# A change to a kernel

A Trainium2 kernel in Tile. Each change is traced through the code before it is run; then its result is given, and at the end why.

## The inputs

From the reference program:

~~~python
kernel_name = 'mk_cond_resid_d1_seqx_r4_1c5ae6'
~~~

The reference program's inputs, by name, type and shape:

~~~text
x: float32 [128, 64, 256]
cond_1024: float32 [128, 256]
L0_cond_w_q: float32 [256, 256]
L0_cond_b_q: float32 [256]
L0_cond_w_k: float32 [256, 256]
L0_cond_b_k: float32 [256]
L0_cond_w_v: float32 [256, 256]
L0_cond_b_v: float32 [256]
L0_cond_w_o: float32 [256, 256]
L0_cond_b_o: float32 [256]
L0_cond_w_f1: float32 [256, 1024]
L0_cond_b_f1: float32 [1024]
L0_cond_w_f2: float32 [1024, 256]
L0_cond_b_f2: float32 [256]
L0_cond_w_ada: float32 [256, 1536]
L0_cond_b_ada: float32 [1536]
~~~

## The kernel

This version passes the check below. Parts that the changes do not touch are left out, as marked.

~~~python
import collections
import heapq
import math
from contextlib import ExitStack
import concourse.bass as bass
import concourse.tile as tile
from concourse import mybir
from concourse.masks import make_identity
from concourse._compat import with_exitstack
F32 = mybir.dt.float32
AF = mybir.ActivationFunctionType
ALU = mybir.AluOpType
AX = mybir.AxisListType
MAXT = 0.9999899864196777
A = math.atanh(MAXT)
# ... lines 16 to 18 left out
SCL = 2.0**-16
RSCL = 2.0**-8
# ... lines 21 to 31 left out
        self.ap, self.tag, self.bufs, self.space = ap, tag, bufs, space
        self.psum = space == "psum"
# ... lines 34 to 38 left out
class Plan:
# ... lines 40 to 42 left out
        self.key = 0
        self.hold = {}
        self.span_, self.share = 2.6, 0.65
        self.filler, self.fill, self.fill_tag = None, (0.0, 0.0), (None, 0)
        self.open = None
    def tile(self, pool, shape, tag, name, bufs, dtype=F32, space="sbuf"):
        ap = pool.tile(shape, dtype, tag=tag, name=name, bufs=bufs)
        b = Buf(ap, tag, bufs, space)
        self.byname[ap.tensor.name] = b
        t = self.tags.setdefault(tag, [])
        b.seq = len(t)
        t.append(b)
        return ap
# ... lines 56 to 68 left out
    def add(self, ways, ins, outs, reserve=(), nbytes=0):
# ... lines 70 to 79 left out
        op.ways, op.eng, op.key, op.nbytes = ways, ways[0][0], (self.key, len(self.ops)), nbytes
        op.deps, op.bufs, op.n, op.fn = set(), [], len(self.ops), None
        seen = set()
        for ap, write in [(a, False) for a in ins] + [(a, True) for a in outs]:
# ... lines 84 to 105 left out
    def group(self, eng, reserve=()):
        plan = self
        class G:
            def __enter__(self):
                plan.open = [eng, [], 0.0, [], [], 0.0]
            def __exit__(self, *a):
                e, fns, occ, ins, outs, lat = plan.open
                plan.open = None
                plan.add([(e, lambda: [f() for f in fns], occ, lat, False)], ins, outs, reserve)
        return G()
    def run(self):
# ... lines 117 to 146 left out
        now, done, dma = 0.0, 0, 0.0
        recent = collections.deque()
        order = []
        def room(o):
# ... lines 151 to 159 left out
        while done < len(ops):
            progress = False
            for e in engines:
# ... lines 163 to 188 left out
                if pick is None:
                    tag, bufs = self.fill_tag
# ... lines 191 to 235 left out
                if o.nbytes:
                    dma = max(dma, now + 2.2) + o.nbytes / 250e3
# ... lines 238 to 259 left out
            while events and events[0][0] <= now + 1e-9:
                _, _, kind, o = heapq.heappop(events)
# ... lines 262 to 288 left out
    def _dve(self, fn, n, rate, ins, lock, more=0.0):
        return ("DVE", fn, 0.068 + n / rate + more, 0.115, lock and not self._ps(*ins))
    def _pool(self, fn, occ):
        return ("POOL", fn, occ, 0.11, True)
    def _act_way(self, fn, n, more=0.0):
        return ("ACT", fn, 0.095 + n / 1240.0 + more, 0.13, False)
    def ts(self, out, in0, s1, s2=None, op0=ALU.mult, op1=None, eng="DVE"):
        n = self._n(out)
        ptr = [s for s in (s1, s2) if not isinstance(s, (int, float, type(None)))]
        kw = {} if op1 is None else {"op1": op1}
        ways = []
        for e in eng.split("/"):
            if e == "DVE":
                rate = 960.0 if self._ps(in0, out) else 1330.0
                fn = lambda: self.nc.vector.tensor_scalar(out, in0, s1, s2, op0, **kw)
                ways.append(self._dve(fn, n, rate, [in0, out], True, 0.025 * len(ptr) * (n > 64)))
            elif e == "POOL":
                if op1 is None:
                    fn = lambda: self.nc.gpsimd.tensor_scalar(out, in0, s1, 1.0, op0, ALU.mult)
                else:
                    fn = lambda: self.nc.gpsimd.tensor_scalar(out, in0, s1, s2, op0, op1)
                ways.append(self._pool(fn, 0.16 + n / 700.0))
            else:
                assert op0 == ALU.mult and op1 in (None, ALU.add)
                if op1 is None:
                    fn2 = lambda: self.nc.scalar.activation(out, in0, AF.Copy, scale=s1)
                else:
                    fn2 = lambda: self.nc.scalar.activation(out, in0, AF.Identity, scale=s1, bias=s2)
                ways.append(self._act_way(fn2, n, 0.08 * len(ptr)))
        self.add(ways, [in0] + ptr, [out])
    def tt(self, out, a, b, op, eng="DVE"):
        n = self._n(out)
        ways = []
        for e in eng.split("/"):
            if e == "DVE":
                fn = lambda: self.nc.vector.tensor_tensor(out, a, b, op)
                ways.append(self._dve(fn, n, 960.0, [a, b], True))
            else:
                fn2 = lambda: self.nc.gpsimd.tensor_tensor(out, a, b, op)
                ways.append(self._pool(fn2, 0.1 + n / 465.0))
        self.add(ways, [a, b], [out])
    def stt(self, out, a, s, b, op0, op1, accum=None):
        n = self._n(out)
        ptr = [] if isinstance(s, (int, float)) else [s]
        fn = lambda: self.nc.vector.scalar_tensor_tensor(
            out, a, s, b, op0, op1, **({} if accum is None else {"accum_out": accum})
        )
        more = 0.05 * len(ptr) * (n > 64) + (0.0 if accum is None else 0.07)
        self.add(
            [self._dve(fn, n, 960.0, [a, b], True, more)], [a, b] + ptr, [out] + ([] if accum is None else [accum])
        )
# ... lines 340 to 342 left out
    def reduce(self, out, a):
        fn = lambda: self.nc.vector.tensor_reduce(out, a, AX.X, ALU.add)
        self.add([self._dve(fn, self._n(a), 960.0, [a], False)], [a], [out])
    def copy(self, out, a, eng="DVE"):
        n = self._n(out)
        ways = []
        for e in eng.split("/"):
            if e == "DVE":
                rate = 960.0 if self._ps(a) else 1330.0
                ways.append(self._dve(lambda: self.nc.vector.tensor_copy(out, a), n, rate, [a], True))
            else:
                ways.append(self._act_way(lambda: self.nc.scalar.activation(out, a, AF.Copy), n))
        self.add(ways, [a], [out])
    def bn(self, out, a):
        self.add([self._dve(lambda: self.nc.vector.bn_stats(out, a), self._n(a), 960.0, [a], False)], [a], [out])
    def act(self, out, a, func, scale=1.0, bias=None, accum=None):
        n = self._n(out)
        ptr = [s for s in (scale, bias) if s is not None and not isinstance(s, (int, float))]
        kw = {}
        if bias is not None:
            kw["bias"] = bias
        if accum is not None:
            kw["accum_out"] = accum
        fn = lambda: self.nc.scalar.activation(out, a, func, scale=scale, **kw)
        more = 0.05 * len(ptr) + (0.11 if accum is not None else 0.0)
# ... lines 368 to 374 stand in the diff
        self.add([("PE", lambda: self.nc.tensor.transpose(out, a, ident), 0.112, 0.2, False)], [a, ident], [out])
    def dmas(self, pairs, nbytes):
        fn = lambda: [self.nc.sync.dma_start(out=o, in_=i) for o, i in pairs]
        self.add([("SP", fn, 0.5 * len(pairs), 0.0, False)], [i for _, i in pairs], [o for o, _ in pairs], nbytes=nbytes)
    def dma(self, out, in_, nbytes, after=None):
        fn = lambda: self.nc.sync.dma_start(out=out, in_=in_)
        self.add([("SP", fn, 0.5, 0.0, False)], [in_], [out], nbytes=nbytes)
        if after is not None:
            self.ops[-1].deps.add(after)
        return self.ops[-1]
@with_exitstack
def kernel_body(
    ctx: ExitStack,
# ... lines 388 to 397 left out
    b_o: bass.AP,
    w_f1: bass.AP,
    b_f1: bass.AP,
    w_f2: bass.AP,
    b_f2: bass.AP,
    w_ada: bass.AP,
    b_ada: bass.AP,
    out: bass.AP,
):
    nc = tc.nc
    P = 128
    B, S, D = x.shape
    H = 16
    HD = D // H
# ... lines 412 to 421 stand in the diff
    sm = ctx.enter_context(tc.tile_pool(name="sm", bufs=2))
    dr = ctx.enter_context(tc.tile_pool(name="dr", bufs=1, space=bass.MemoryType.DRAM))
    ps = ctx.enter_context(tc.tile_pool(name="ps", bufs=4, space=bass.MemoryType.PSUM))
    pl = Plan(nc, tc)
    def T(shape, tag, name, bufs=2):
        return pl.tile(wk, shape, tag, name, bufs)
    def C(shape, name):
        return pl.tile(const, shape, name, name, 1)
# ... lines 430 to 438 stand in the diff
    ones = C([P, 1], "ones")
    nc.vector.memset(ones, 1.0)
    onesP = C([P, P], "onesP")
    nc.vector.memset(onesP, 1.0)
    first = C([P, P], "first")
    nc.vector.memset(first, 0.0)
    nc.vector.memset(first[0:1, :], 1.0)
    par = C([P, 2], "par")
# ... lines 447 to 485 stand in the diff
        sm_, df, sv = sc("sm"), sc("df"), sc("sv")
        pl.tt(sm_, st[:, :, 1], st[:, :, 4], ALU.add)
        pl.tt(df, st[:, :, 1], st[:, :, 4], ALU.subtract)
        pl.tt(sv, st[:, :, 2], st[:, :, 5], ALU.add)
        s2 = sc("s2")
        pl.tt(s2, sm_, sm_, ALU.mult)
        pl.tt(df, df, df, ALU.mult)
        pl.stt(sv, df, D / 4.0, sv, ALU.mult, ALU.add)
        pl.stt(vv, s2, D / 4.0, sv, ALU.mult, ALU.add)
        m, rn = sc("m"), sc("rn")
        pl.ts(m, vv, EPS2, SCL, ALU.max, ALU.mult)
        rsqrt_core(rn, m, tag + "rn", room)
        nn, l1, l2, c, mm_, z = sc("nn"), sc("l1"), sc("l2"), sc("c"), sc("mm"), sc("z")
        pl.stt(nn, m, RSCL / SCL, rn, ALU.mult, ALU.mult)
        pl.ts(mm_, m, 1.0 / SCL, SMALL * SMALL, ALU.mult, ALU.min)
        pl.ts(nn, nn, MAXT, None, ALU.min)
        pl.ts(z, mm_, 1.0 / 11, None, ALU.mult)
        pl.act(l1, nn, AF.Ln, scale=1.0, bias=ones)
        pl.act(l2, nn, AF.Ln, scale=-1.0, bias=ones)
        for k in range(4, 0, -1):
            pl.stt(z, z, 1.0 / (2 * k + 1), mm_, ALU.add, ALU.mult)
        pl.tt(l1, l1, l2, ALU.subtract)
        pl.stt(l1, l1, 0.5 * RSCL, rn, ALU.mult, ALU.mult)
        pl.stt(z, z, 1.0, l1, ALU.add, ALU.subtract)
        pl.stt(z, nn, SMALL, z, ALU.is_lt, ALU.mult)
        pl.tt(c, z, l1, ALU.add)
        q, rq = sc("q"), sc("rq")
        pl.tt(q, c, c, ALU.mult)
        pl.stt(q, q, 1.0 / D, sv, ALU.mult, ALU.mult)
        pl.ts(q, q, LN_EPS, None, ALU.add)
# ... lines 516 to 526 stand in the diff
        pl.tt(m, m, p2, ALU.mult)
        pl.ts(m, m, TANH_M, None, ALU.min)
        a_, b_ = TANH_A, TANH_B
        k, d = sc("k"), sc("d")
        pl.stt(k, m, a_[1] / a_[0], m, ALU.add, ALU.mult)
        pl.stt(d, m, b_[1] / b_[0], m, ALU.add, ALU.mult)
        for c in a_[2:6]:
            pl.stt(k, k, c / a_[0], m, ALU.add, ALU.mult)
        pl.stt(d, d, b_[2] / b_[0], m, ALU.add, ALU.mult)
        pl.ts(d, d, b_[3] / b_[0], b_[0] / a_[0], ALU.add, ALU.mult)
        rd = sc("rd")
        pl.recip(rd, d)
        pl.stt(k, k, a_[6] / a_[0], rd, ALU.add, ALU.mult)
        pl.tt(k, k, f, ALU.mult)
        pl.stt(k, r[:, 1, :], RSCL, k, ALU.mult, ALU.min)
        y2, xy = sc("y2"), sc("xy")
        pl.tt(y2, k, k, ALU.mult)
        pl.tt(y2, y2, p2, ALU.mult)
        pl.tt(xy, k, xpd, ALU.mult)
        t1, den = sc("t1"), sc("den")
        pl.stt(t1, xy, 2.0, y2, ALU.mult, ALU.add)
        pl.tt(den, x2, y2, ALU.mult)
        pl.stt(den, xy, 2.0, den, ALU.mult, ALU.add)
        pl.ts(den, den, 1.0, EPS, ALU.add, ALU.max)
        rq = sc("rq")
        pl.recip(rq, den)
        a, b = sc("a", 2), sc("b", 2)
        pl.stt(a, t1, 1.0, rq, ALU.add, ALU.mult)
        pl.stt(b, x2, 1.0, k, ALU.subtract, ALU.mult)
        pl.stt(b, b, -1.0, rq, ALU.mult, ALU.mult)
        return a, b
# ... lines 558 to 568 stand in the diff
    pl.dma(bada[0], b_ada[0:512].partition_broadcast(P), 256 * KB)
# ... lines 570 to 576 stand in the diff
    cols = [slice(k * D, (k + 1) * D) for k in range(3)]
    pl.dmas([(wqkv[:, :, c], w.rearrange("(c p) f -> p c f", p=P)) for c, w in zip(cols, (w_q, w_k, w_v))], 768 * KB)
    pl.dmas([(bqkv[:, c], b.partition_broadcast(P)) for c, b in zip(cols, (b_q, b_k, b_v))], 384 * KB)
    for c in range(2):
        behind.append(pl.dma(wada[1][c], w_ada[c * P : (c + 1) * P, 512 : 6 * D], 512 * KB))
    for n in (1, 2):
        behind.append(pl.dma(bada[n], b_ada[n * 512 : (n + 1) * 512].partition_broadcast(P), 256 * KB))
    condT = T([P, 2, B], "kT", "condT", 1)
    cps = bank("cps")
    with pl.group("PE"):
        for c in range(2):
            pl.tr(cps[:, c * B : (c + 1) * B], cond_sb[:, c * P : (c + 1) * P], ident)
    pl.copy(condT.rearrange("p c b -> p (c b)"), cps[:, : 2 * B])
    parts = {}
    for k0, nk in ((0, 2), (2, 1), (3, 2), (5, 1)):
        parts[k0] = pl.tile(dr, [B, nk * D], f"ada_d{k0}", f"ada_d{k0}", 1)
    for n in range(3):
        aps = bank(f"aps{n}")
        with pl.group("PE"):
            for c in range(2):
                w = wada[0][c] if n == 0 else wada[1][c][:, (n - 1) * 512 : n * 512]
                pl.mm(aps, condT[:, c, :], w, c == 0, c == 1)
        for h in range(2):
            k = 2 * n + h
            part = slice(h * D, (h + 1) * D)
            one = 1.0 if k in (1, 4) else 0.0
            pl.stt(ada[n][:, part], aps[:, part], one, bada[n][:, part], ALU.add, ALU.add)
            if k in (1, 2, 4, 5):
                k0 = k - 1 if k in (1, 4) else k
                lo = max(0, k0 - 2 * n) * D
                if k in (1, 2, 5):
                    wrote = pl.dma(parts[k0], ada[n][:, lo : (h + 1) * D], (k - k0 + 1) * 128 * KB)
                else:
                    pl.dma(parts[3][:, 0:D], ada[1][:, D : 2 * D], 128 * KB)
# ... lines 611 to 624 stand in the diff
            )
        for j in range(NJ // 2):
            tw = bank(f"tw{j}")
            with pl.group("PE"):
                for k in range(2):
                    for c in range(2):
                        jj = 2 * j + k
                        pl.tr(
                            tw[:, k * D + c * P : k * D + (c + 1) * P],
                            w1[2 * c + jj // 4][:, jj % 4 * P : (jj % 4 + 1) * P], ident,
                        )
            pl.copy(wt[j][:, :, D : 2 * D], tw.rearrange("p (k d) -> p k d", k=2), eng="ACT/DVE")
        b1r = [T([P, P], "jx", f"b1r{j}", 2) for j in range(NJ)]
        for c in range(3):
            wp_ = bank(f"wmp{c}")
            for j in range(NJ):
                r = wt[j // 2][:, j % 2, :]
                if c < 2:
                    pl.mm(wp_, r[:, D + c * P : D + (c + 1) * P], r, j == 0, j == NJ - 1)
                else:
                    pl.ts(b1r[j], onesP, b1[:, j : j + 1], None, ALU.mult)
                    pl.mm(wp_, b1r[j], r, j == 0, j == NJ - 1)
            if c < 2:
                pl.copy(wm[:, c, :], wp_, eng="ACT/DVE")
            else:
                pl.copy(bm[:, 0:D], wp_[:, 0:D], eng="ACT/DVE")
                pl.ts(bm[:, D : 2 * D], wp_[:, D : 2 * D], 2.0, None, ALU.mult, eng="ACT/DVE")
        b1sq, bbp = small([P, 1], "b1sq", 1), bank("bbp")
        pl.stt(small([P, NJ], "b1j", 1), b1, 1.0, b1, ALU.mult, ALU.mult, accum=b1sq)
        pl.mm(bbp[:, 0:1], onesP, b1sq, True, True)
        pl.copy(bb, bbp[:, 0:1])
    def rows(dst, i0, n, k0, nk):
        for a in range(2):
            part = parts[k0]
            src = bass.AP(part.tensor, part.offset + (2 * i0 + a) * nk * D, [[0, S], [2 * nk * D, n], [1, nk * D]])
            op = pl.dma(dst[a * S : (a + 1) * S], src, S * n * nk * D * 4)
            if i0 == 2 and a == 1 and rows.last is None:
                rows.last = op
# ... lines 663 to 686 stand in the diff
            for c in range(2):
                for t in range(4):
# ... lines 689 to 695 stand in the diff
            j1 = T([P, D], "ja", f"j1{tag}{t}", 1)
            pl.act(j1, w[:, t, :], AF.Square, accum=w2c[:, t : t + 1])
            j2 = T([P, D], "ja", f"j2{tag}{t}", 1)
# ... lines 699 to 736 stand in the diff
        tq5 = tq.rearrange("p (a t f s) -> p a t f s", a=2, t=2, f=2)
        with pl.group("PE", [kT, qx]):
            for a in range(2):
                for t in range(2):
                    for f in range(2):
                        c0 = a * 256 + f * P
                        pl.tr(tq5[:, a, t, f, :], u[:, t, c0 : c0 + P], ident)
        for e in range(2):
            pl.act(
                qx.rearrange("p t f e s -> p (t f) e s")[:, :, e, :],
                tq5[:, 0].rearrange("p t f s -> p (t f) s"), AF.Copy, scale=par[:, e : e + 1],
            )
        pl.copy(kT.rearrange("p t f s -> p (t f s)"), tq[:, 512:1024], eng="DVE/ACT")
        pt = T([P, 4, 2, 2, 2, S], "pt", f"pt{tag}", 1)
        sc = [dbl(f"sc{tag}{k}").rearrange("p (r t f n) -> p r t f n", r=2, t=2, f=2) for k in range(2)]
        with pl.group("PE", [pt]):
            for t in range(2):
                for f in range(2):
                    for b in range(2):
                        for rg in range(4):
                            rows_ = slice(32 * rg, 32 * rg + 32)
                            toks = slice(S * b, S * b + S)
                            pl.mm(sc[rg // 2][toks, rg % 2, t, f], kT[rows_, t, f, toks], qx[rows_, t, f, :, toks], True, True)
# ... lines 760 to 766 stand in the diff
        avh = av.rearrange("p (b x) -> p b x", b=2)[:, :, : 16 * (HD + 1)].rearrange("p b (t h e) -> p b t h e", t=2, h=8)
        with pl.group("PE", [z]):
            for t in range(2):
                for h in range(8):
                    rg, e = h // 2, h % 2
                    for f in range(2):
                        for b in range(2):
                            toks = slice(S * b, S * b + S)
                            f_ = f ^ b
                            pl.mm(
                                avh[S * f_ : S * f_ + S, b, t, h, :], pt[toks, rg, t, f_, e, :], ve[toks, t, 8 * f_ + h, :],
                                True, True,
                            )
        rd = small([P, 2, 2, 8, 1], "rd")
        for b in range(2):
            pl.recip(rd[:, b], avh[:, b, :, :, HD : HD + 1])
            pl.tt(z[:, :, b], avh[:, b, :, :, 0:HD], rd[:, b].to_broadcast([P, 2, 8, HD]), ALU.mult)
        zT = T([P, 2, 2, 2, S], "zT", f"zT{tag}", 1)
        tz = bank(f"tz{tag}").rearrange("p (x f s) -> p x f s", x=4, f=2)
        zf = z.rearrange("p t b h d -> p (t b) (h d)")
        with pl.group("PE", [zT]):
            for k in range(4):
                pl.tr(tz[:, k].rearrange("p f s -> p (f s)"), zf[:, k, :], ident)
        for f in range(2):
            pl.copy(zT[:, f].rearrange("p t b s -> p (t b) s"), tz[:, :, f, :], eng="ACT/DVE")
# ... lines 792 to 888 stand in the diff
            pl.bn(st[:, i - i0, :], tile_of(i))
        norm_scalars(st, "n1", i1 - i0, *(t[:, i0:i1] for t in (s_all, o_all, x2_all)), BATCH)
    def passing(i):
        if i % 2 == 0:
# ... lines 893 to 916 stand in the diff
_INS = ["x", "cond_1024"] + [
    "L0_cond_" + n
    for n in (
        "w_q b_q w_k b_k w_v b_v w_o b_o w_f1 b_f1 w_f2 b_f2 w_ada b_ada".split()
    )
]
def kernel(**inputs):
    import numpy as _np
    import concourse.bacc as _bacc
    import concourse.tile as _tile
    from concourse import mybir as _mybir
    from concourse.bass_utils import run_bass_kernel_spmd as _run
    nc = _bacc.Bacc("TRN2", target_bir_lowering=False, num_devices=1)
    arrays, args = {}, []
    for name in _INS:
        a = _np.ascontiguousarray(inputs[name])
        arrays[f"in_{name}_dram"] = a
        args.append(
            nc.dram_tensor(
                f"in_{name}_dram", a.shape, _mybir.dt.from_np(a.dtype), kind="ExternalInput"
            ).ap()
        )
    shape = tuple(inputs["x"].shape)
    args.append(nc.dram_tensor("out_0_dram", shape, _mybir.dt.float32, kind="ExternalOutput").ap())
# ... lines 941 to 944 left out
~~~

## The check

Each version is built for the chip and then run in the instruction-level simulator with its race detector on. The run must end, and the outputs must be finite and agree with the reference within bounds. A version can fail by a data race, a semaphore race, a deadlock, NaN or inf, wrong values, a read of memory that it has not written, or a refusal by the build. The simulator fills memory that was never written with NaN and refuses most reads of bytes that still belong to an earlier tile. Tile gives a tile its slot at its first write; tiles of one tag take their slots in the order in which the code first writes them, while other ready work may be reordered; a deadlock over slots is found when the kernel is built.

## Change 1, to the kernel above

~~~diff
--- before.py
+++ after.py
@@ -368,7 +368,12 @@
         self.add([self._act_way(fn, n, more)], [a] + ptr, [out] + ([] if accum is None else [accum]))
     def mm(self, out, lhsT, rhs, start, stop):
         n, k = self._n(rhs), lhsT.shape[0]
-        occ = 2 * max(n / 1200.0 + 0.002, 0.11) if k == 128 else 0.031 if k == 64 else 0.0356
+        if k == 128:
+            occ = 2 * max(n / 1200.0 + 0.002, 0.11)
+        elif k == 64:
+            occ = 0.031
+        else:
+            occ = 0.0356 if n < 256 else n / 800.0
         fn = lambda: self.nc.tensor.matmul(out, lhsT=lhsT, rhs=rhs, start=start, stop=stop)
         self.add([("PE", fn, occ, 0.2, False)], [lhsT, rhs], [out])
     def tr(self, out, a, ident):
@@ -412,10 +417,11 @@
     FF = w_f1.shape[1]
     NJ = FF // P
     NT = B * S // P
-    G = 4
-    NG = NT // G
+    G = 8
+    NQ = NT // 4
+    GROUPS = [[0]] + [[q, q + 1] for q in range(1, NQ - 1, 2)] + [[NQ - 1]]
     R = _beta(HD / 2, 0.5) / _beta(D / 2, 0.5)
-    assert S == 64 and D == 256 and NT % G == 0 and G % 4 == 0
+    assert S == 64 and D == 256 and NQ % 2 == 0
     assert math.sqrt(H) / R < 1.0
     const = ctx.enter_context(tc.tile_pool(name="const", bufs=1))
     wk = ctx.enter_context(tc.tile_pool(name="wk", bufs=2))
@@ -430,9 +436,9 @@
     def small(shape, tag, bufs=2):
         return pl.tile(sm, shape, tag, tag, bufs)
     def bank(name):
-        return pl.tile(ps, [P, 512], "bank", name, 4, space="psum")
+        return pl.tile(ps, [P, 512], "bank", name, 2, space="psum")
     def dbl(name):
-        return pl.tile(ps, [P, 1024], "dbl", name, 2, space="psum")
+        return pl.tile(ps, [P, 1024], "dbl", name, 3, space="psum")
     nc.scalar.preload_act_table_set("natural_log_exp_and_others")
     ident = C([P, P], "ident")
     make_identity(nc, ident)
@@ -447,39 +453,42 @@
     nc.vector.tensor_reduce(
         par, ident.rearrange("p (g e s) -> p e g s", e=2, s=HD), AX.XY, ALU.add
     )
+    GC = A * RSCL
     ves = [C([P, 2, H, HD + 1], f"ve{k}") for k in range(2)]
     for v in ves:
-        nc.vector.memset(v, R)
+        nc.vector.memset(v, R / GC)
     x_t = x.rearrange("(i a) s d -> (a s) i d", a=2)
     out_t = out.rearrange("(i a) s d -> (a s) i d", a=2)
     KB = 1024
     xs = {}
-    def load_x(g):
-        t = T([P, G, D], "x", f"x{g}", 2)
-        for h in range(G // 4):
-            i0 = g * G + 4 * h
-            pl.dma(t[:, 4 * h : 4 * h + 4, :], x_t[:, i0 : i0 + 4, :], 512 * KB, rows.last if g else None)
-        xs[g] = t
+    def load_x(q):
+        xs[q] = T([P, 4, D], "x", f"x{q}", 4)
+        pl.dma(xs[q], x_t[:, 4 * q : 4 * q + 4, :], 512 * KB, rows.last if q else None)
     def rsqrt_core(o, ss, tag, room=0):
-        shape = list(ss.shape)
-        room = [P, max(shape[1], room)] if len(shape) == 2 else shape
-        e = small(room, tag + "e", 2)[:, : shape[1]]
+        n = ss.shape[-1]
+        room = list(ss.shape[:-1]) + [max(n, room)]
+        e = small(room, tag + "e", 2)[..., :n]
         pl.act(e, ss, AF.Ln)
         pl.act(e, e, AF.Exp, scale=-0.5)
-        t = small(room, tag + "t", 2)[:, : shape[1]]
+        t = small(room, tag + "t", 2)[..., :n]
         pl.tt(t, e, ss, ALU.mult)
         pl.stt(t, t, -0.5, e, ALU.mult, ALU.mult)
         pl.stt(o, t, 1.5, e, ALU.add, ALU.mult)
-    def rsqrt_scaled(ss, tag):
-        shape = list(ss.shape)
-        m = small(shape, tag + "m", 2)
+    def rsqrt_scaled(ss, tag, room=0):
+        n = ss.shape[-1]
+        shape = list(ss.shape[:-1]) + [max(n, room)]
+        m = small(shape, tag + "m", 2)[..., :n]
         pl.ts(m, ss, EPS2, SCL, ALU.max, ALU.mult)
-        o = small(shape, tag + "o", 2)
-        rsqrt_core(o, m, tag)
+        o = small(shape, tag + "o", 2)[..., :n]
+        rsqrt_core(o, m, tag, room)
         return o
-    def clip_factor(o, ss, tag):
+    def clip_factor(o, ss, tag, inv=None):
         r = rsqrt_scaled(ss, tag)
         pl.ts(o, r, A * RSCL, 1.0, ALU.mult, ALU.min)
+        if inv is not None:
+            t = small(list(ss.shape), tag + "i")
+            pl.stt(t, ss, RSCL / A, r, ALU.mult, ALU.mult)
+            pl.ts(inv, t, 1.0, None, ALU.max)
     def norm_scalars(st, tag, n, s, o, vv, room=0):
         def sc(k, bufs=1):
             return small([P, max(n, room)], tag + k, bufs)[:, :n]
@@ -516,11 +525,12 @@
         rsqrt_core(rq, q, tag + "rq", room)
         pl.tt(s, c, rq, ALU.mult)
         pl.stt(o, sm_, -0.5, s, ALU.mult, ALU.mult)
-    def mobius_scalars(x2, wp, xpd, tag):
+    def mobius_scalars(x2, wp, xpd, tag, n):
         def sc(k, bufs=1):
-            return small([P, G], tag + k, bufs)
-        p2 = wp[:, 1, :]
-        r = rsqrt_scaled(wp, tag + "r")
+            return small([P, G], tag + k, bufs)[:, :n]
+        wp = wp[:, :, :n]
+        x2, xpd, p2 = x2[:, :n], xpd[:, :n], wp[:, 1, :]
+        r = rsqrt_scaled(wp, tag + "r", G)
         f, m = sc("f"), sc("m")
         pl.ts(f, r[:, 0, :], A * RSCL, 1.0, ALU.mult, ALU.min)
         pl.tt(m, f, f, ALU.mult)
@@ -558,11 +568,15 @@
     cond_sb = T([P, D], "z", "cond_sb", 1)
     pl.dma(cond_sb, cond, 128 * KB)
     wada, bada, ada, behind = [], [], [], []
-    for n, w in ((0, 512), (1, 1024)):
-        wada.append([T([P, w], "yTm" if n else "hT", f"wada{n}{c}", 2 if n else NJ + 1) for c in range(2)])
-    for n in range(3):
-        bada.append(T([P, 512], "hT", f"bada{n}", NJ + 1))
-        ada.append(T([P, 512], "hT", f"ada{n}", NJ + 1))
+    def pair_of(name, tag, bufs):
+        t = T([P, 2, 512], tag, name, bufs)
+        return [t[:, 0, :], t[:, 1, :]]
+    wada.append(pair_of("wada0", "x1", 6))
+    wada.append([T([P, 1024], "yTm", f"wada1{c}", 2) for c in range(2)])
+    bada += pair_of("bada0", "x1", 6)
+    (ada0, ada1), (bada_, ada_) = pair_of("ada0", "x1", 6), pair_of("bada2", "x1", 6)
+    bada.append(bada_)
+    ada += [ada0, ada1, ada_]
     for c in range(2):
         pl.dma(wada[0][c], w_ada[c * P : (c + 1) * P, 0:512], 256 * KB)
     load_x(0)
@@ -570,7 +584,7 @@
     wqkv = C([P, 2, 3 * D], "wqkv")
     bqkv = C([P, 3 * D], "bqkv")
     wo = C([P, 2, D], "wo")
-    bo = C([P, D], "bo")
+    bo = C([P, 2 * D], "bo")
     b1 = C([P, NJ], "b1")
     b2 = C([P, D], "b2")
     wm, bm, bb = C([P, 2, 2 * D], "wm"), C([P, 2 * D], "bm"), C([P, 1], "bb")
@@ -611,14 +625,15 @@
                     pl.dma(parts[3][:, D : 2 * D], ada[2][:, 0:D], 128 * KB)
     def load_rest():
         pl.dma(wo, w_o.rearrange("(c p) f -> p c f", p=P), 256 * KB, wrote)
-        pl.dma(bo, b_o.partition_broadcast(P), 128 * KB, wrote)
+        for t in range(2):
+            pl.dma(bo[:, t * D : (t + 1) * D], b_o.partition_broadcast(P), 128 * KB, wrote)
         pl.dma(b1, b_f1.rearrange("(j p) -> p j", p=P), 4 * KB, wrote)
         w1 = []
         for k in range(4):
-            w1.append(T([P, 512], "hT", f"w1_{k}", NJ + 1))
+            w1.append(T([P, 512], "f" if k < 2 else "gm", f"w1_{k}", 2))
             pl.dma(w1[k], w_f1[k // 2 * P : (k // 2 + 1) * P, k % 2 * 512 : (k % 2 + 1) * 512], 256 * KB, wrote)
         pl.dma(b2, b_f2.partition_broadcast(P), 128 * KB, wrote)
-        wt = [T([P, 2, 2 * D], "wt", f"wt{j}", NJ // 2) for j in range(NJ // 2)]
+        wt = [T([P, 2, 2 * D], "p2", f"wt{j}", 4) for j in range(NJ // 2)]
         for j in range(NJ // 2):
             pl.dma(
                 wt[j][:, :, 0:D], w_f2[2 * j * P : (2 * j + 2) * P].rearrange("(j p) f -> p j f", p=P), 256 * KB, wrote
@@ -663,24 +678,24 @@
                 for o in behind:
                     o.deps.add(op)
     rows.last = None
-    def modulated(src, l0, i0, s, o, k0, tag):
-        y = T([P, 4, D], "y" + tag[0], f"y{tag}", 1)
+    def modulated(src, i0, s, o, k0, tag):
+        y = T([P, 4, D], "y" + tag[0], f"y{tag}", 2)
         nss = small([P, 4], "nss" + tag[0])
         for t in range(4):
-            pl.ts(y[:, t, :], src[:, l0 + t, :], s[:, t : t + 1], o[:, t : t + 1], ALU.mult, ALU.add, eng="ACT/DVE")
+            pl.ts(y[:, t, :], src[:, t, :], s[:, t : t + 1], o[:, t : t + 1], ALU.mult, ALU.add, eng="ACT/DVE")
         for h in range(2):
             hs_ = slice(2 * h, 2 * h + 2)
             md = T([P, 2, 2 * D], "md" + tag[0], f"md{tag}{h}", 2)
             rows(md, i0 + 2 * h, 2, k0, 2)
             pl.tt(y[:, hs_, :], y[:, hs_, :], md[:, :, D : 2 * D], ALU.mult)
-            pl.tt(y[:, hs_, :], y[:, hs_, :], md[:, :, 0:D], ALU.add, eng="DVE/POOL" if i0 < G else "POOL")
+            pl.tt(y[:, hs_, :], y[:, hs_, :], md[:, :, 0:D], ALU.add, eng="DVE/POOL" if i0 < 4 else "POOL")
         for t in range(4):
             j = T([P, D], "ja", f"jy{tag}{t}", 1)
             pl.act(j, y[:, t, :], AF.Square, accum=nss[:, t : t + 1])
-        f = small([P, 4], "fy" + tag[0])
-        clip_factor(f, nss, "cf" + tag[0])
-        return y, f
-    def transposed(y, tag):
+        f, inv = small([P, 4], "fy" + tag[0]), small([P, 4], "fi" + tag[0])
+        clip_factor(f, nss, "cf" + tag[0], inv)
+        return y, f, inv
+    def transposed(y, inv, tag):
         yT = T([P, 2, 512], "yT" + tag[0], f"yT{tag}", 2)
         tp = dbl(f"tp{tag}")
         with pl.group("PE", [yT]):
@@ -689,7 +704,13 @@
                     pl.tr(tp[:, c * 512 + t * P : c * 512 + (t + 1) * P], y[:, t, c * P : (c + 1) * P], ident)
         for c in range(2):
             pl.copy(yT[:, c, :], tp[:, c * 512 : (c + 1) * 512], eng="ACT/DVE")
-        return yT
+        rT = T([P, 4, P], "rT" + tag[0], f"rT{tag}", 2)
+        rp = bank(f"rp{tag}")
+        with pl.group("PE", [rT]):
+            for t in range(4):
+                pl.tr(rp[:, t * P : (t + 1) * P], inv[:, t : t + 1].to_broadcast([P, P]), ident)
+        pl.copy(rT.rearrange("p t s -> p (t s)"), rp, eng="ACT/DVE")
+        return yT, rT
     def gated(w, gt, p, x_row, w2c, p2c, xpc, tag):
         pl.tt(p, w, gt, ALU.mult)
         for t in range(2):
@@ -699,38 +720,53 @@
             pl.act(j2, p[:, t, :], AF.Square, accum=p2c[:, t : t + 1])
             j3 = T([P, D], "jd", f"j3{tag}{t}", 1)
             pl.stt(j3, x_row[:, t, :], 1.0, p[:, t, :], ALU.mult, ALU.mult, accum=xpc[:, t : t + 1])
-    def attention_pair(l, i0, t0, yT, fy, x_g, x1, wp, xpd):
+    def attention_pair(i0, t0, yT, rT, rq, x_q, x1, w2c, p2c, xpc):
         tag = f"a{i0}"
-        u = T([P, 2, 3 * D], "u", f"u{tag}", 2)
-        for t in range(2):
-            qk = dbl(f"qkv{tag}{t}")
-            cols = slice((t0 + t) * P, (t0 + t + 1) * P)
-            with pl.group("PE", [u]):
-                for n0, n1_ in ((0, 512), (512, 768)):
-                    for c in range(2):
-                        pl.mm(qk[:, n0:n1_], yT[:, c, cols], wqkv[:, c, n0:n1_], c == 0, c == 1)
-            pl.stt(u[:, t, :], qk[:, 0 : 3 * D], fy[:, t0 + t : t0 + t + 1], bqkv, ALU.mult, ALU.add)
-        hs = small([P, 6, H + 1], "hs")
-        for t in range(2):
-            usq = T([P, 3, D], "usq", f"usq{tag}{t}", 1)
-            pl.act(usq.rearrange("p a d -> p (a d)"), u[:, t, :], AF.Square)
-            pl.reduce(hs[:, 3 * t : 3 * t + 3, 0:H], usq.rearrange("p a (h e) -> p a h e", e=HD))
-        pl.reduce(hs[:, :, H : H + 1], hs[:, :, 0:H])
-        r = rsqrt_scaled(hs.rearrange("p a h -> p (a h)"), "rh").rearrange("p (a h) -> p a h", h=H + 1)
-        lim = small([P, 6, 1], "lim")
-        pl.ts(lim, r[:, :, H : H + 1], R * A * RSCL, R, ALU.mult, ALU.min)
-        g = small([P, 6, H], "g")
-        pl.stt(g, r[:, :, 0:H], A * RSCL, lim.to_broadcast([P, 6, H]), ALU.mult, ALU.min)
+        qk = dbl(f"qk{tag}").rearrange("p (t n) -> p t n", t=2)
+        vv = bank(f"vv{tag}").rearrange("p (t n) -> p t n", t=2)
+        u = T([P, 2, 512], "u", f"u{tag}", 2)
+        with pl.group("PE", [u]):
+            for t in range(2):
+                cols = slice((t0 + t) * P, (t0 + t + 1) * P)
+                for c in range(2):
+                    pl.mm(qk[:, t], yT[:, c, cols], wqkv[:, c, 0:512], c == 0, False)
+                    pl.mm(vv[:, t], yT[:, c, cols], wqkv[:, c, 512:768], c == t == 0, False)
+            for t, o_, r, n0, n1_, stop in (
+                (0, qk, 0, 0, 512, True), (1, qk, 32, 0, 512, True), (0, vv, 64, 512, 768, False), (1, vv, 64, 512, 768, True)
+            ):
+                pl.mm(o_[:, t], rT[r : r + 1, t0 + t, :], bqkv[r : r + 1, n0:n1_], False, stop)
+        hs = small([P, 2, 3, H], "hs")
+        usq = T([P, 2, 512], "usq", f"usq{tag}", 1)
+        vsq = T([P, 2, D], "vsq", f"vsq{tag}", 1)
+        pl.act(usq, qk, AF.Square)
+        pl.act(vsq, vv, AF.Square)
+        pl.reduce(hs[:, :, 0:2, :].rearrange("p t a h -> p t (a h)"), usq.rearrange("p t (h e) -> p t h e", e=HD))
+        pl.reduce(hs[:, :, 2, :], vsq.rearrange("p t (h e) -> p t h e", e=HD))
+        hf, lim = small([P, 2, 3], "hf"), small([P, 2, 3], "lim")
+        pl.reduce(hf.rearrange("p t a -> p (t a)"), hs.rearrange("p t a h -> p (t a) h"))
+        pl.stt(lim, hf, 1.0 / R**2, rq[:, t0 : t0 + 2].unsqueeze(2).to_broadcast([P, 2, 3]), ALU.mult, ALU.max)
+        hsf = hs.rearrange("p t a h -> p (t a) h")
+        pl.stt(
+            hsf, hsf, 1.0, lim.rearrange("p t a -> p (t a)").unsqueeze(2).to_broadcast([P, 6, H]), ALU.mult, ALU.max
+        )
+        hs1 = hs.rearrange("p t a h -> p (t a h)")
+        e, g = small([P, 6 * H], "rhe"), small([P, 6 * H], "g")
+        pl.act(e, hs1, AF.Ln, scale=SCL)
+        pl.act(e, e, AF.Exp, scale=-0.5)
+        pl.stt(hs1, hs1, SCL, e, ALU.mult, ALU.mult)
+        pl.stt(hs1, hs1, -0.5, e, ALU.mult, ALU.mult)
+        pl.stt(g, hs1, 1.5, e, ALU.add, ALU.mult)
+        g4 = g.rearrange("p (t a h) -> p t a h", t=2, a=3)
         ve = ves[(i0 // 2) % 2]
         for t in range(2):
-            uq = u[:, t, 0:512].rearrange("p (a e) -> p a e", e=HD)
-            gq = g[:, 3 * t : 3 * t + 2, :].rearrange("p a h -> p (a h)")
-            pl.tt(uq, uq, gq.unsqueeze(2).to_broadcast([P, 2 * H, HD]), ALU.mult, eng="POOL")
-        for t in range(2):
             pl.tt(
-                ve[:, t, :, 0:HD], u[:, t, 512:768].rearrange("p (h e) -> p h e", e=HD),
-                g[:, 3 * t + 2, :].unsqueeze(2).to_broadcast([P, H, HD]), ALU.mult,
+                u[:, t].rearrange("p (h e) -> p h e", e=HD), qk[:, t].rearrange("p (h e) -> p h e", e=HD),
+                g4[:, t, 0:2].rearrange("p a h -> p (a h)").unsqueeze(2).to_broadcast([P, 2 * H, HD]), ALU.mult,
             )
+        pl.tt(
+            ve[:, :, :, 0:HD], vv.rearrange("p t (h e) -> p t h e", e=HD),
+            g4[:, :, 2].unsqueeze(3).to_broadcast([P, 2, H, HD]), ALU.mult,
+        )
         kT = T([P, 2, 2, P], "kT", f"kT{tag}", 1)
         qx = T([P, 2, 2, 2, P], "qx", f"qx{tag}", 1)
         tq = dbl(f"tq{tag}")
@@ -760,7 +796,7 @@
         for k in range(2):
             pl.act(
                 pt[:, 2 * k : 2 * k + 2].rearrange("p r t f e s -> p (r t f e s)"),
-                sc[k].rearrange("p r t f n -> p (r t f n)"), AF.Exp, scale=1.0 / math.sqrt(HD),
+                sc[k].rearrange("p r t f n -> p (r t f n)"), AF.Exp, scale=GC * GC / math.sqrt(HD),
             )
         z = T([P, 2, 2, 8, HD], "z", f"z{tag}", 1)
         av = dbl(f"av{tag}")
@@ -792,97 +828,114 @@
         zTf = zT.rearrange("p c t b s -> p c (t b s)")
         gt = T([P, 2, D], "ga", f"ga{tag}", 2)
         rows(gt, i0, 2, 2, 1)
-        wps = bank(f"wp{tag}")
+        wps = WPS(f"wp{tag}")
         with pl.group("PE"):
             for t in range(2):
                 for c in range(2):
-                    pl.mm(wps[:, t * D : (t + 1) * D], zTf[:, c, t * P : (t + 1) * P], wo[:, c, :], c == 0, False)
-                pl.mm(wps[:, t * D : (t + 1) * D], first, bo, False, True)
-        gated(
-            wps.rearrange("p (t d) -> p t d", t=2), gt, x1[:, l : l + 2, :], x_g[:, l : l + 2, :], wp[:, 0, l : l + 2], wp[:, 1, l : l + 2],
-            xpd[:, l : l + 2], tag,
-        )
-    def attention(g):
-        x_g = xs[g]
-        s, o, x2 = (t[:, g * G : (g + 1) * G] for t in (s_all, o_all, x2_all))
-        x1 = T([P, G, D], "x1", f"x1_{g}", 3)
+                    pl.mm(wps[:, t], zTf[:, c, t * P : (t + 1) * P], wo[:, c, :], c == t == 0, False)
+            pl.mm(wps.rearrange("p t d -> p (t d)"), first, bo, False, True)
+        gated(wps, gt, x1[:, t0 : t0 + 2, :], x_q[:, t0 : t0 + 2, :], w2c, p2c, xpc, tag)
+    def WPS(name):
+        return bank(name).rearrange("p (t d) -> p t d", t=2)
+    def attention(quads):
+        n = 4 * len(quads)
         wp, xpd = small([P, 2, G], "wpa"), small([P, G], "xpa")
-        for qd in range(G // 4):
-            i0 = g * G + 4 * qd
+        x1s = []
+        for k, qd in enumerate(quads):
+            pl.key = qd
+            i0 = 4 * qd
             tag = f"a{i0}"
-            y, fy = modulated(x_g, 4 * qd, i0, s[:, 4 * qd : 4 * qd + 4], o[:, 4 * qd : 4 * qd + 4], 0, tag)
-            yT = transposed(y, tag)
+            x_q = xs[qd]
+            x1 = T([P, 4, D], "x1", f"x1_{qd}", 6)
+            x1s.append(x1)
+            y, fy, inv = modulated(x_q, i0, s_all[:, i0 : i0 + 4], o_all[:, i0 : i0 + 4], 0, tag)
+            yT, rT = transposed(y, inv, tag)
+            rq = small([P, 4], "rq")
+            pl.stt(rq, inv, (A / R) ** 2, inv, ALU.mult, ALU.mult)
             for pr in range(2):
-                attention_pair(4 * qd + 2 * pr, i0 + 2 * pr, 2 * pr, yT, fy, x_g, x1, wp, xpd)
-        a, b = mobius_scalars(x2, wp, xpd, "ma")
-        for i in range(G):
-            ax = T([P, D], "jx", f"ax{g}_{i}", 2)
-            pl.ts(ax, x_g[:, i, :], a[:, i : i + 1], None, ALU.mult, eng="ACT/POOL")
-            pl.stt(x1[:, i, :], x1[:, i, :], b[:, i : i + 1], ax, ALU.mult, ALU.add)
-        return x1
-    def mlp(g, x1):
-        st = small([P, G, 6], "n2st")
-        for i in range(G):
-            pl.bn(st[:, i, :], x1[:, i, :])
+                c = slice(4 * k + 2 * pr, 4 * k + 2 * pr + 2)
+                attention_pair(i0 + 2 * pr, 2 * pr, yT, rT, rq, x_q, x1, wp[:, 0, c], wp[:, 1, c], xpd[:, c])
+        a, b = mobius_scalars(x2_all[:, 4 * quads[0] :], wp, xpd, "ma", n)
+        for i in range(n):
+            x_q, x1 = xs[quads[i // 4]], x1s[i // 4]
+            ax = T([P, D], "jx", f"ax{quads[0]}_{i}", 2)
+            pl.ts(ax, x_q[:, i % 4, :], a[:, i : i + 1], None, ALU.mult, eng="ACT/POOL")
+            pl.stt(x1[:, i % 4, :], x1[:, i % 4, :], b[:, i : i + 1], ax, ALU.mult, ALU.add)
+        return x1s
+    def mlp(quads, x1s):
+        n = 4 * len(quads)
+        key = pl.key
+        st = small([P, G, 6], "n2st")[:, :n, :]
+        for i in range(n):
+            pl.bn(st[:, i, :], x1s[i // 4][:, i % 4, :])
         s, o, x2 = small([P, G], "n2s"), small([P, G], "n2o"), small([P, G], "n2vv", 3)
-        norm_scalars(st, "n2", G, s, o, x2)
-        p2 = T([P, G, D], "p2", f"p2_{g}", 2)
+        norm_scalars(st, "n2", n, s[:, :n], o[:, :n], x2[:, :n], G)
         wp, xpd = small([P, 2, G], "wpm"), small([P, G], "xpm")
-        for qd in range(G // 4):
-            l0 = 4 * qd
-            i0 = g * G + l0
+        p2s = []
+        for kq, qd in enumerate(quads):
+            pl.key = key + kq * 0.5
+            i0 = 4 * qd
             tag = f"m{i0}"
-            y, fy = modulated(x1, l0, i0, s[:, l0 : l0 + 4], o[:, l0 : l0 + 4], 3, tag)
-            for t in range(4):
-                pl.ts(y[:, t, :], y[:, t, :], fy[:, t : t + 1], None, ALU.mult, eng="ACT/DVE")
-            yT = transposed(y, tag)
+            x1 = x1s[kq]
+            lq = slice(4 * kq, 4 * kq + 4)
+            y, fy, inv = modulated(x1, i0, s[:, lq], o[:, lq], 3, tag)
+            yT, rT = transposed(y, inv, tag)
+            p2 = T([P, 4, D], "p2", f"p2_{qd}", 4)
+            p2s.append(p2)
             nh, hw = small([P, 4], "nh"), []
             for m in (1, 0):
-                for k in range(2):
-                    hp = bank(f"h{'wm'[m]}{tag}{k}")
-                    if not m:
-                        hw.append(hp)
-                    with pl.group("PE"):
-                        for t in range(2 * k, 2 * k + 2):
-                            o_ = hp[:, t % 2 * D : (t % 2 + 1) * D]
+                hp = dbl(f"h{'wm'[m]}{tag}")
+                o_ = [hp[:, t * D : (t + 1) * D] for t in range(4)]
+                with pl.group("PE"):
+                    for t0 in range(2):
+                        for t in (t0, t0 + 2):
                             for c in range(2):
-                                pl.mm(o_, yT[:, c, t * P : (t + 1) * P], wm[:, c, m * D : (m + 1) * D], c == 0, False)
-                            pl.mm(o_, first, bm[:, m * D : (m + 1) * D], False, True)
+                                pl.mm(o_[t], yT[:, c, t * P : (t + 1) * P], wm[:, c, m * D : (m + 1) * D], c == t0 == 0, False)
+                        for t in (t0, t0 + 2):
+                            r = 64 * m + 32 * (t // 2)
+                            pl.mm(o_[t], rT[r : r + 1, t, :], bm[r : r + 1, m * D : (m + 1) * D], False, t0 == 1)
+                for t in range(4):
                     if m:
-                        for t in range(2 * k, 2 * k + 2):
-                            j = T([P, D], "jd", f"jh{tag}{t}", 1)
-                            pl.stt(j, hp[:, t % 2 * D : (t % 2 + 1) * D], 1.0, y[:, t, :], ALU.mult, ALU.mult, accum=nh[:, t : t + 1])
+                        j = T([P, D], "jd", f"jh{tag}{t}", 1)
+                        pl.stt(j, o_[t], 1.0, y[:, t, :], ALU.mult, ALU.mult, accum=nh[:, t : t + 1])
+                    else:
+                        hw.append(o_[t])
+            f2 = small([P, 4], "f2")
+            pl.tt(f2, fy, fy, ALU.mult)
+            pl.tt(nh, nh, f2, ALU.mult)
             pl.ts(nh, nh, bb, None, ALU.add)
             fh = small([P, 4], "fh")
             clip_factor(fh, nh, "ch")
+            pl.tt(fh, fh, fy, ALU.mult)
             for k in range(2):
                 f = T([P, 2, D], "f", f"f{tag}{k}", 2)
                 gt = T([P, 2, D], "gm", f"gm{tag}{k}", 2)
                 rows(gt, i0 + 2 * k, 2, 5, 1)
                 for t in range(2):
                     tt_ = 2 * k + t
-                    pl.stt(f[:, t, :], hw[k][:, t * D : (t + 1) * D], fh[:, tt_ : tt_ + 1], b2, ALU.mult, ALU.add)
-                l = l0 + 2 * k
+                    pl.stt(f[:, t, :], hw[tt_], fh[:, tt_ : tt_ + 1], b2, ALU.mult, ALU.add)
+                c = slice(4 * kq + 2 * k, 4 * kq + 2 * k + 2)
                 gated(
-                    f, gt, p2[:, l : l + 2, :], x1[:, l : l + 2, :], wp[:, 0, l : l + 2], wp[:, 1, l : l + 2],
-                    xpd[:, l : l + 2], f"{tag}{k}",
+                    f, gt, p2[:, 2 * k : 2 * k + 2, :], x1[:, 2 * k : 2 * k + 2, :], wp[:, 0, c], wp[:, 1, c],
+                    xpd[:, c], f"{tag}{k}",
                 )
-        a, b = mobius_scalars(x2, wp, xpd, "mm")
-        for i in range(G):
+        a, b = mobius_scalars(x2, wp, xpd, "mm", n)
+        for i in range(n):
+            x1, p2, t = x1s[i // 4], p2s[i // 4], i % 4
+            i0 = 4 * quads[i // 4]
             if i % 2 == 0:
-                xr = T([P, 2, D], "xr", f"xr{g}_{i}", 2)
-                pl.dma(xr, x_t[:, g * G + i : g * G + i + 2, :], 256 * KB, rows.last)
-            bx = T([P, D], "jx", f"bx{g}_{i}", 2)
-            pl.stt(bx, x1[:, i, :], a[:, i : i + 1], xr[:, i % 2, :], ALU.mult, ALU.add)
-            pl.stt(p2[:, i, :], p2[:, i, :], b[:, i : i + 1], bx, ALU.mult, ALU.add)
-            if i % 4 == 3:
-                i0 = g * G + i - 3
-                pl.dma(out_t[:, i0 : i0 + 4, :], p2[:, i - 3 : i + 1, :], 512 * KB)
+                xr = T([P, 2, D], "xr", f"xr{i0}_{t}", 2)
+                pl.dma(xr, x_t[:, i0 + t : i0 + t + 2, :], 256 * KB, rows.last)
+            bx = T([P, D], "jx", f"bx{i0}_{t}", 2)
+            pl.stt(bx, x1[:, t, :], a[:, i : i + 1], xr[:, i % 2, :], ALU.mult, ALU.add)
+            pl.stt(p2[:, t, :], p2[:, t, :], b[:, i : i + 1], bx, ALU.mult, ALU.add)
+            if t == 3:
+                pl.dma(out_t[:, i0 : i0 + 4, :], p2, 512 * KB)
     def warm():
-        wt = ps.tile([P, 512], F32, tag="bank", name="wt", bufs=4)
+        wt = ps.tile([P, 512], F32, tag="bank", name="wt", bufs=2)
         nc.tensor.matmul(wt[:, 0:P], lhsT=ident, rhs=ident, start=True, stop=True)
     s_all, o_all, x2_all = C([P, NT], "s_all"), C([P, NT], "o_all"), C([P, NT], "x2_all")
-    BATCH = 6 * G
+    BATCH = 24
     def statistics(i0, i1, tile_of):
         st = small([P, BATCH, 6], "n1st", 1)[:, : i1 - i0, :]
         for i in range(i0, i1):
@@ -893,24 +946,24 @@
             t = passing.t = T([P, 2, D], "xp", f"xp{i}", 2)
             pl.dma(t, x_t[:, i : i + 2, :], 256 * KB, rows.last)
         return passing.t[:, i % 2, :]
-    LAG = 3
-    MKEY = []
-    batches = {0: (1, 2), 1: (2, 5), 3: (5, 10), 8: (10, 16)}
-    for g in range(NG):
-        pl.key = g
-        if g == 0:
-            statistics(0, G, lambda i: xs[0][:, i, :])
-            load_rest()
-        else:
-            load_x(g)
-        x1 = attention(g)
-        if g in batches:
-            pl.key = g + 0.5
-            statistics(batches[g][0] * G, batches[g][1] * G, passing)
-        pl.key = MKEY[g] if g < len(MKEY) else g + LAG
-        mlp(g, x1)
+    LAG = 3.5
+    batches = {0: (1, 3), 1: (3, 5), 3: (5, 10), 7: (10, 16)}
+    for quads in GROUPS:
+        for q in quads:
+            pl.key = q
+            if q == 0:
+                statistics(0, 4, lambda i: xs[0][:, i, :])
+                load_rest()
+            else:
+                load_x(q)
+        x1s = attention(quads)
+        if quads[0] in batches:
+            pl.key = quads[0] + 0.5
+            statistics(batches[quads[0]][0] * 4, batches[quads[0]][1] * 4, passing)
+        pl.key = quads[-1] + LAG
+        mlp(quads, x1s)
     pl.hold = {"PE": (0.3, 9999.0), "DVE": (0.2, 60.0)}
-    pl.filler, pl.fill, pl.fill_tag = warm, (8.0, 9999.0), ("bank", 4)
+    pl.filler, pl.fill, pl.fill_tag = warm, (8.0, 9999.0), ("bank", 2)
     pl.run()
     pl.issue()
     kernel_body.plan = pl
~~~

### Trace

1. The hunks, in order.
 - `mm`: cost figure for K below 64 only.
 - `G = 8`, `NQ`, `GROUPS`: one-quad and two-quad groups.
 - PSUM tags: `bank` 4 to 2, `dbl` 2 to 3.
 - `ves` memset becomes `R / GC`; `x` becomes four tiles of `[P,4,D]`.
 - `rsqrt_*`, `clip_factor`: padded shapes and an `inv` output. `mobius_scalars` takes `n`.
 - Setup tiles move from `hT` to `x1`, `f`, `gm`, `p2`; `bo` doubles.
 - `modulated` and `transposed` return `inv` and a new `rT`.
 - `attention_pair`: bias enters by one-row matmuls; new scalars.
 - `attention`, `mlp`, main loop: per-quad tiles, two-quad scalars, new batches.

2. PSUM space. `bank` is 512 fp32 = 2 KiB, one bank, twice; `dbl` is two banks, three times. 2 + 6 = 8 banks, exactly all of them. `warm` and `fill_tag` follow with 2. The `sc` pair takes two of the three `dbl` slots. Closed on space.

3. Accumulation bits in `attention_pair`. `qk[:, t]` is a full bank per t, started by `c == 0`. `vv` holds both t in one bank, and only `c == t == 0` starts. At t=1, c=0 the columns 256..511 have their bits cleared by that first start, so the write overwrites; c=1 adds. The Trainium skill's PSUM page gives this as a legal idiom: one first flag per bank, with disjoint columns. In `wps`, `c == t == 0` does the same and the single 512-wide bias matmul adds to both halves; `bo` now has both copies loaded.

4. Do one-row matmuls from different row tiles meet in one bank? The tuple gives qk t=0 r=0, qk t=1 r=32, vv r=64 twice. Each bank sees one row tile beside the K=128 matmuls, which occupy all rows. In `mlp`, `r = 64 * m + 32 * (t // 2)`: m=1 gives 64 for t=0,1 (first bank) and 96 for t=2,3 (second bank); m=0 gives 0 and 32. Again one row tile per bank. Starts 0, 32, 64, 96 are legal tile positions, and the existing score matmuls slice `rows_` at all four.

5. `mlp` flags. With t0=0, t=0 and t=2 each start their own bank. With t0=1, t=1 and t=3 never start; their columns are clear, so c=0 overwrites and c=1 adds. The t=0 bias came before, but it sets bits only on columns 0..255. Closed.

6. Who fills the one-row operands? `bqkv` is loaded with `partition_broadcast(P)`, so rows 0, 32 and 64 hold the bias. `bm` comes from `pl.mm(wp_, b1r[j], r, ...)`, where `b1r[j]` has equal columns, so all 128 output rows agree and rows 0, 32, 64, 96 are written. `rT` is the transpose of `inv[:, t : t + 1].to_broadcast([P, P])`: every row carries inv over tokens. A zero step along the free dimension keeps dim 0 as the partition.

7. Algebra of the attention. `clip_factor`: r = 256/sqrt(ss), so t = sqrt(ss)/A and inv = max(1, t) = 1/f. Then qk = yW + inv*b = inv*u. The old g was min(A/|u_h|, RA/|u|, R). On the scaled u it is A divided by max(|u'_h|, |u'|/R, A*inv/R). Squared, the terms are hs, `hf / R**2` and `(A / R) ** 2 * inv * inv`, as coded. The refined `g` is 256/sqrt(hs), lacking GC = A/256. Scores lack GC squared, supplied by `scale=GC * GC / math.sqrt(HD)`. Values lack GC, and the denominator column is `R / GC`, so the quotient is unchanged.

8. Algebra of the MLP. For m=1, sum(hp*y) = yMy + inv*bm·y; times f² gives f²yMy + f*bm·y, the old value on scaled y. For m=0, `fh` is multiplied by `fy`, and fy*inv = 1. Closed.

9. Operands. `pl.tt(u..., qk..., g4...)`, the `ve` product, `gated`, `jh` and `f` each have one PSUM tensor. The new Pool work touches SBUF only. The `ve` product uses three free dimensions, the shape that the `z` product already has. `hs` is written in full: `[:, :, 0:2]` by `usq`, `[:, :, 2]` by `vsq`.

10. Loop bounds. `batches` ends at 16, so NQ is 16: groups [0], [1,2], ..., [13,14], [15]. Batch 0 covers quads 1–2, batch 1 quads 3–4, batch 3 quads 5–9, batch 7 quads 10–15. Group [9,10] follows batch 7. The widest is 6*4 = 24 = `BATCH`. The last group has n=4 and reads `x2_all[:, 60:][:, :4]`. Only columns :n are written and read in `wp` and `xpd`. Closed.

11. SBUF in bytes per partition. Constants are about 27300. Work tags: x 16384, x1 24576, z 2048, yT 16384, kT 2048, qx 4096, f and gm 8192, p2 16384, jx 2048, y 16384, md 16384, ja and jd 2048, rT 8192, u 8192, usq 4096, vsq 2048, pt 8192, zT 2048, ga 4096, xr 4096, xp 4096. These sum to 172032. The `sm` pool, padded, comes to about 10600. Total about 209900 of about 212,800 (about 208 KiB). Tight, by about 3 KB, but it fits on the printed tags.

12. Setup tiles. `wada0`, `bada0`, `ada0` and `bada2` take four of six `x1` slots, at 4096 bytes like `x1`. `w1` shares `f` and `gm`, `wt` shares `p2`; all are read out by the weight merge before the MLP's tiles need the slots.

13. Does sharing one tile between `bada[0]` and `bada[1]` close a cycle? The load of `bada[1]` is in `behind` and waits for `rows.last`, which reads `parts[0]`, made from `ada[0]`, which reads `bada[0]`. If `Plan.add` took dependences by whole tile, `stt` for ada[0] would wait on the later load, and a cycle would stand. If it compares regions, halves `t[:, 0, :]` and `t[:, 1, :]` are disjoint. The deciding lines of `add` are left out, so no failure can be placed here.

14. Slot cycles. At attention of quad 6 the live `x1` are 1 to 6, six slots; the MLP of [1,2], keys 5.5 and 6, needs no new `x1` and frees two. `p2` needs two per group out of four; `x` two per group out of four. `ya` and `ym` have two slots, and each is consumed within its quad. The `reserve` lists name the next tile. No cycle in the printed lines.

15. Forecast. The riskiest access is the one-row bias matmul into shared banks; `r = 64 * m + 32 * (t // 2)` and the attention tuple hold each bank to one row tile, and the start flags leave bits right. The remaining doubts are the dependence granularity of step 13 and the narrow SBUF margin. A pass is the likelier result.

Verdict before the run: it passes the check (chance of passing: 75 in 100).

### Result

The version passed the check. It also gave the right result on a Trainium2 chip.

## Why change 1 passed

A near version failed with a data race:

~~~text
PsumBankConflict: PSUM bank conflict (core 0): PE WRITE(vva0_194) and the earlier PE WRITE(vva0_194) both use PSUM bank 1, partitions 0-31, and nothing orders them: the earlier instruction is PE instruction #62 and engine PE is only synchronized with PE instructions through #57. PSUM collision: two Tensor Engine matmuls from different row tiles (stationary operands at SBUF partitions 0 and 32, tiling mode 32x128) write the same PSUM bank quadrant (partitions 0-127 and 0-127) without ordering. The PE array runs different row tiles of one tiling mode concurrently; on trn2 this is NRT error 1004 (PSUM_COLLISION) at 4 or more fp32 columns per matmul and silently wrong sums at 1-2 columns.
[cut]
~~~

From that version to this one (the hunks that bear on the fault; one other is left out):

~~~diff
--- before.py
+++ after.py
@@ -709,14 +705,11 @@
         for c in range(2):
             pl.copy(yT[:, c, :], tp[:, c * 512 : (c + 1) * 512], eng="ACT/DVE")
-        rf = rfs[(i_of(tag) // 4) % 2 + (2 if tag[0] == "m" else 0)]
-        pl.copy(rf.rearrange("p (t k) -> p t k", k=32)[:, :, 0], inv)
-        rT = T([P, P], "rT" + tag[0], f"rT{tag}", 2)
+        rT = T([P, 4, P], "rT" + tag[0], f"rT{tag}", 2)
         rp = bank(f"rp{tag}")
         with pl.group("PE", [rT]):
-            pl.tr(rp[:, 0:P], rf, ident)
-        pl.copy(rT, rp[:, 0:P], eng="ACT/DVE")
+            for t in range(4):
+                pl.tr(rp[:, t * P : (t + 1) * P], inv[:, t : t + 1].to_broadcast([P, P]), ident)
+        pl.copy(rT.rearrange("p t s -> p (t s)"), rp, eng="ACT/DVE")
         return yT, rT
-    def i_of(tag):
-        return int(tag[1:])
     def gated(w, gt, p, x_row, w2c, p2c, xpc, tag):
         pl.tt(p, w, gt, ALU.mult)
@@ -734,7 +727,4 @@
         u = T([P, 2, 512], "u", f"u{tag}", 2)
         with pl.group("PE", [u]):
-            def bias(t, o_, n0, n1_, stop):
-                r_ = slice(32 * (t0 + t), 32 * (t0 + t) + 32)
-                pl.mm(o_[:, t], rT[r_, :], bqkv[r_, n0:n1_], False, stop)
             for t in range(2):
                 cols = slice((t0 + t) * P, (t0 + t + 1) * P)
@@ -742,9 +732,8 @@
                     pl.mm(qk[:, t], yT[:, c, cols], wqkv[:, c, 0:512], c == 0, False)
                     pl.mm(vv[:, t], yT[:, c, cols], wqkv[:, c, 512:768], c == t == 0, False)
-                if t == 0:
-                    bias(0, vv, 512, 768, False)
-            bias(1, vv, 512, 768, True)
-            bias(0, qk, 0, 512, True)
-            bias(1, qk, 0, 512, True)
+            for t, o_, r, n0, n1_, stop in (
+                (0, qk, 0, 0, 512, True), (1, qk, 32, 0, 512, True), (0, vv, 64, 512, 768, False), (1, vv, 64, 512, 768, True)
+            ):
+                pl.mm(o_[:, t], rT[r : r + 1, t0 + t, :], bqkv[r : r + 1, n0:n1_], False, stop)
         hs = small([P, 2, 3, H], "hs")
         usq = T([P, 2, 512], "usq", f"usq{tag}", 1)
@@ -904,6 +893,6 @@
                                 pl.mm(o_[t], yT[:, c, t * P : (t + 1) * P], wm[:, c, m * D : (m + 1) * D], c == t0 == 0, False)
                         for t in (t0, t0 + 2):
-                            r_ = slice(32 * t, 32 * t + 32)
-                            pl.mm(o_[t], rT[r_, :], bm[r_, m * D : (m + 1) * D], False, t0 == 1)
+                            r = 64 * m + 32 * (t // 2)
+                            pl.mm(o_[t], rT[r : r + 1, t, :], bm[r : r + 1, m * D : (m + 1) * D], False, t0 == 1)
                 for t in range(4):
                     if m:
~~~

The easiest place to break is `vv`: both token tiles share one 2 KiB bank, and each gets a bias matmul with a short contraction. The rule comes from the message and from the Trainium skill's PSUM page: two TensorE writes from different row tiles of one tiling mode must not run unordered into one bank quadrant.

In the near version `r_ = slice(32 * (t0 + t), ...)` tied the row tile to the token tile. For t0 = 0 that gives stationary partitions 0 and 32, both writing `vv`: exactly the partitions, and the tile `vva0_194`, in the message. The pair is therefore likely `bias(0, vv, ...)` and `bias(1, vv, ...)`.

Here the tuple sends both `vv` biases through r = 64, while `qk` uses 0 and 32 in separate banks. This is possible because `inv[:, t : t + 1].to_broadcast([P, P])` puts the same inv row on every partition of `rT`.

`mlp` gets the same treatment. The near version's `32 * t` put tiles 0 and 32, then 64 and 96, in shared banks (not run as far as the message shows). Now `r = 64 * m + 32 * (t // 2)` leaves one row tile per bank. The K = 128 matmuls span all rows, so they are not a second row tile of that mode. The one-start-per-bank flags keep the sums right.

The trace in hindsight. Step 4 decided it: it listed the row tile for each bank and found one apiece, which the near version's message confirms as the real risk. Steps 3 and 5 closed the accumulation bits.

Step 9 is false in "The new Pool work touches SBUF only": the change adds no Pool instruction and removes one, the `eng="POOL"` product on `uq`. Step 1 is wrong on one source tag: the `wt` tiles reach `p2` from their own tag `wt`, not from `hT`.

The space total in step 11 recounts: 172032 for the printed `wk` tags; its `sm` figure is an estimate. Step 13 rested on the left-out body of `add`; the pass settles that no cycle arises there. The pass also settles the narrow SBUF margin and the slot question of step 14.

To carry over. When short-contraction matmuls are added to accumulate into a shared PSUM bank, tabulate the stationary operand's start partition against the destination bank for each loop index, and check that no bank receives two unordered row tiles of one tiling mode.
